# A change to a kernel

A Trainium2 kernel in raw Bass. Each change is traced through the code before it is run; then its result is given, and at the end why.

## The inputs

From the reference program:

~~~python
kernel_name = 'mk_seq_preln_d1_jaxref_r8_23dd58'
~~~

The reference program's inputs, by name, type and shape:

~~~text
L0_attn_hidden: float32 [8, 512, 128]
L0_attn_w_norm_in: float32 [128]
L0_attn_w_in_proj: float32 [128, 1544]
L0_attn_conv_w: float32 [256, 1, 4]
L0_attn_conv_b: float32 [256]
L0_attn_w_dt: float32 [8, 256]
L0_attn_b_dt: float32 [256]
L0_attn_A_log: float32 [8]
L0_attn_D: float32 [8]
L0_attn_w_norm_out: float32 [256]
L0_attn_w_out_proj: float32 [256, 128]
L0_ffn_gate_w: float32 [128, 4]
L0_ffn_gate_b: float32 [4]
L0_ffn_sw1: float32 [2, 128, 512]
L0_ffn_sb1: float32 [2, 512]
L0_ffn_sw2: float32 [2, 512, 128]
L0_ffn_sb2: float32 [2, 128]
L0_ffn_rw1: float32 [4, 128, 512]
L0_ffn_rb1: float32 [4, 512]
L0_ffn_rw2: float32 [4, 512, 128]
L0_ffn_rb2: float32 [4, 128]
~~~

## The kernel

This version passes the check below. Parts that the changes do not touch are left out, as marked.

~~~python
from contextlib import ExitStack
import numpy as np
import concourse.bass as bass
from concourse import mybir
ALU = mybir.AluOpType
ACT = mybir.ActivationFunctionType
AX_X = mybir.AxisListType.X
F32 = mybir.dt.float32
F32R = mybir.dt.float32r
BF16 = mybir.dt.bfloat16
P = 128
NCH = 4
SEQ = NCH * P
DI = 256
NB = DI // P
NH = 8
NP = NH // 2
HD = DI // NH
NS = 64
NG = 6
NE = 4
NF = 4
NBLK = NG * NF
TAPS = 4
RING = 3
LAG = 2
CHUNKS_FROM = 12
# ... lines 28 to 32 left out
def nth(s, per, k):
    if isinstance(s, int) and s * per + k <= 0:
        return None
    return s * per + k
def is_seq(s, n):
    return isinstance(s, int) and s == n
def build(nc, a, out):
    n_seq = a["hidden"].shape[0]
    x_dram = a["hidden"].rearrange("s (c p) d -> s p c d", p=P)
    out_dram = out.rearrange("s (c p) d -> s p c d", p=P)
    with ExitStack() as ctx:
# ... lines 44 to 47 left out
        bank = [ctx.enter_context(nc.psum_tensor(f"bank{i}", [P, 512], F32)) for i in range(8)]
        HID = bank[0:2]
        FOUT = bank[2]
        TR = bank[3]
        MAIN = bank[4:8]
# ... lines 53 to 62 left out
        BT = sb("BT", [P, NP, SEQ])
        CT = sb("CT", [P, NP, SEQ])
# ... lines 65 to 77 left out
        conv_w = sb("conv_w", [P, NB, TAPS])
# ... lines 79 to 93 left out
        late = sb("late", [P, 2 * NG * 512])
        wf_raw = late[:].rearrange("p (a n f) -> p a n f", a=2, n=NG)
# ... lines 96 to 99 left out
        w1h = sb("w1h", [P, NG, 512], F32R)
        w1l = sb("w1l", [P, NG, 512], F32R)
        w2h = sb("w2h", [P, NG, NF, P], F32R)
        w2l = sb("w2l", [P, NG, NF, P], F32R)
# ... lines 104 to 114 left out
        xpad = sb("xpad", [P, NB, TAPS - 1 + SEQ])
# ... lines 116 to 124 left out
        btok = sb("btok", [P, NP * P])
        seg = sb("seg", [P, 2, NH, P])
        mg = sb("mg", [P, 2, NP, P])
        xw = sb("xw", [P, NP, 2, HD])
        grow = sb("grow", [P, 2, NP, P])
        CTe = sb("CTe", [P, NP, P])
        state = sb("state", [P, 2, NP, 2 * HD])
        state_m = sb("state_m", [P, NP, 2 * HD])
# ... lines 133 to 214 left out
        mg_ready = sem("mg_ready")
        xw_ready = sem("xw_ready")
        y_psum = sem("y_psum")
        s_psum = sem("s_psum")
        state_step = sem("state_step")
# ... lines 220 to 246 left out
        wbc_in = sem("wbc_in")
        hid_psum = sem("hid_psum")
        act_h_ready = sem("act_h_ready")
        act_l_ready = sem("act_l_ready")
        second_done = sem("second_done")
        shared_ready = sem("shared_ready")
        term_ready = sem("term_ready")
        acc_ready = sem("acc_ready")
        outT_psum = sem("outT_psum")
        out_ready = sem("out_ready")
        out_stored = sem("out_stored")
        block = ctx.enter_context(nc.Block())
        def made(s, j):
            if is_seq(s, 0):
                return nth(s, 14, ((j + 2) % 4 if j < 4 else j) + 1)
            return nth(s, 14, (25 - j if j > 11 else j) + 1)
        def bodies(eng, opening, body):
            opening()
            body(1, 0, None)
            body(2, 1, 0)
            with eng.Fori(3, n_seq - 1) as s:
                body(s, s - 1, s - 2)
            body(n_seq - 1, n_seq - 2, n_seq - 3)
            body(None, n_seq - 1, n_seq - 2)
            body(None, None, n_seq - 1)
        def sum_bank(s, b):
            return MAIN[3] if is_seq(s, n_seq - 1) and (b < 8 or b // 4 in (3, 5)) else FOUT
        def block_at(i, prev, older):
            q, b = (older, NBLK - LATE + i) if i < LATE else (prev, i - LATE)
            return None if q is None or i < 0 else (q, b)
        def at(k):
            return slice(k * P, (k + 1) * P)
        @block.sync
        def _(sp_eng):
            sp_eng.dma_start(x_in[:], x_dram[0]).then_inc(x_loaded, 16)
            for lo, hi, landed in ((256, 512, wx_in), (0, 256, wz_in), (512, 1536, wbc_w_in)):
                sp_eng.dma_start(w_raw[:, lo:hi], a["w_in_proj"][:, lo:hi]).then_inc(landed, 16)
            src = [a["sb1"].rearrange("n (b p) -> (n b) p", p=P), a["rb1"].rearrange("n (b p) -> (n b) p", p=P),
                   a["sb2"], a["rb2"], a["conv_b"].rearrange("(b p) -> b p", p=P), a["w_norm_out"].rearrange("(b p) -> b p", p=P)]
            r = 0
            for v in src:
                sp_eng.dma_start(rows[r:r + v.shape[0], :], v).then_inc(rows_in, 16)
                r += v.shape[0]
            sp_eng.dma_start(conv_w[:], a["conv_w"].rearrange("(b p) one k -> p b (one k)", p=P)).then_inc(conv_in, 16)
            sp_eng.dma_start(gb[:], a["gate_b"].partition_broadcast(P)).then_inc(small_in, 16)
            sp_eng.dma_start(gw[:], a["gate_w"]).then_inc(small_in, 16)
            sp_eng.dma_start(w_out_raw[:], a["w_out_proj"].rearrange("(b p) o -> p b o", p=P)).then_inc(small_in, 16)
            sp_eng.wait_ge(wbc_w_in, 16)
            sp_eng.dma_start(wf_raw[:, 0, 0:2, :], a["sw1"].rearrange("n d f -> d n f")).then_inc(wf1_in, 16)
            sp_eng.dma_start(wf_raw[:, 0, 2:6, :], a["rw1"].rearrange("n d f -> d n f")).then_inc(wf1_in, 16)
            sp_eng.dma_start(wf_raw[:, 1, 0:2, :].rearrange("p n (b o) -> p n b o", o=P),
                             a["sw2"].rearrange("n (b p) o -> p n b o", p=P)).then_inc(wf2_in, 16)
            sp_eng.dma_start(wf_raw[:, 1, 2:6, :].rearrange("p n (b o) -> p n b o", o=P),
# ... lines 300 to 312 left out
            def body(s, prev, older):
# ... lines 314 to 321 left out
                if s is not None:
                    if (v := nth(s, 8, 0)) is not None:
# ... lines 324 to 326 left out
                        sp_eng.wait_ge(state_step, nth(s, 8, 0))
# ... lines 328 to 341 left out
                if s is not None and not is_seq(s, n_seq - 1):
# ... lines 343 to 348 left out
                if prev is not None:
                    if (v := nth(prev, 4, 0)) is not None:
                        sp_eng.wait_ge(term_ready, v)
# ... lines 352 to 355 left out
                if s is not None:
# ... lines 357 to 360 left out
                    sp_eng.wait_ge(state_step, nth(s, 8, 3))
                    growth_rows(s, 3)
            opening()
            for s in range(1, n_seq):
                body(s, s - 1, s - 2 if s > 1 else None)
            body(None, n_seq - 1, n_seq - 2)
            body(None, None, n_seq - 1)
            sp_eng.wait_ge(out_stored, 16 * n_seq)
        @block.tensor
        def _(pe):
            mm = nc.tensor.matmul
            def split(dst, stat_h, stat_l, mov_h, mov_l):
                mm(dst, stat_h, mov_l, start=True, stop=False)
                mm(dst, stat_l, mov_h, start=False, stop=False)
                return mm(dst, stat_h, mov_h, start=False, stop=True)
            def keep_busy(dst, n):
                for _ in range(n):
                    mm(dst[:], w1h[:, 0, 0:P], w1h[:, 1, :], start=True, stop=True)
            def keep_busy_early(n):
                for _ in range(n):
                    mm(FOUT[:, 0:P], ident[:], ident[:], start=True, stop=True)
            def hn_transposes(s):
                if (v := nth(s, 3, 0)) is not None:
                    pe.wait_ge(btok_ready, v)
                for c in range(NCH):
                    pe.wait_ge(hn_ready, nth(s, 4, c + 1))
                    ins = nc.tensor.transpose(TR[:, at(c)], hn[:, c, :], ident[:])
                ins.then_inc(hnT_psum, 1)
            def proj(s, j):
                dst = MAIN[j % 4 if j > 1 else 1]
                if j == 1 and is_seq(s, 0):
                    dst = MAIN[0]
                    pe.wait_ge(cols_set, 2)
                pe.wait_ge(hTl_ready, nth(s, 1, 1))
                if is_seq(s, 0) and j in (2, 6):
                    pe.wait_ge(weights_set, 2 if j == 2 else 5)
                if j == 1 and not is_seq(s, 0):
                    pe.wait_ge(xpad_ready, nth(s, 2, 1))
                if j == 4 and (v := nth(s, 8, 0)) is not None:
                    pe.wait_ge(y_steps, v)
                if j == 0 and (v := nth(s, 8, 0)) is not None:
                    pe.wait_ge(state_step, v)
                if j == 2 and (v := nth(s, 4, 0)) is not None:
                    pe.wait_ge(x1_ready, v)
                if j in (4, 5):
                    pe.wait_ge(xpad_ready, nth(s, 2, 2))
                if j in (6, 7):
                    pe.wait_ge(dtv_ready, nth(s, 2, j - 5))
                if j in (8, 9):
                    pe.wait_ge(sz_ready, nth(s, 2, j - 7))
                if j >= 10:
                    dst = MAIN[j - 10]
                    last, per, k = ((b_third_ready, 1, 1), (b_ready, 3, 3), (xs_ready, 2, 1), (xs_ready, 2, 2))[j - 10]
                    pe.wait_ge(last, nth(s, per, k))
                    if j == 12 and not is_seq(s, 0):
                        pe.wait_ge(lneg_ready, nth(s, 1, 1))
                if j < 2:
                    ins = split(dst[:], wh[:, X0 + j * P:X0 + (j + 1) * P], wl[:, X0 + j * P:X0 + (j + 1) * P], hTh[:], hTl[:])
                elif j < 4:
                    for k in range(2):
                        c = 2 * (j - 2) + k
                        ins = split(dst[:, k * DI:(k + 1) * DI], hTh[:, at(c)], hTl[:, at(c)], wh[:, DT0:DT0 + DI], wl[:, DT0:DT0 + DI])
                elif j < 6:
                    k = Z0 + (j - 4) * P
                    ins = split(dst[:], wh[:, k:k + P], wl[:, k:k + P], hTh[:], hTl[:])
                else:
                    k = B0 + (j - 6) * P
                    ins = split(dst[:], wh[:, k:k + P], wl[:, k:k + P], hTh[:], hTl[:])
                ins.then_inc(proj_psum, 1)
            def x_tokens(s, i):
# ... lines 431 to 433 left out
                for j in range(2):
                    for b in range(NB):
                        ins = nc.tensor.transpose(MAIN[2 + i][:, at(2 * j + b)], yT[:, b, at(2 * i + j)], ident[:])
                ins.then_inc(xtok_psum, 1)
            def lcs(s):
                if is_seq(s, 0):
# ... lines 440 to 443 left out
                sums = FOUT if is_seq(s, 0) else MAIN[2]
                mm(sums[:, 0:32], upto[:], dta[:, :, 0:NH], start=True, stop=True)
                mm(sums[:, P:2 * P], dta[:].rearrange("p c q -> p (c q)"), upto[:], start=True, stop=True).then_inc(lcs_psum, 1)
            def b_tokens(s, c, prev, older):
                if c == 0:
# ... lines 449 to 454 left out
                    if is_seq(s, 0):
                        pe.wait_ge(gfold_set, 1)
                else:
                    pe.wait_ge(btok_ready, nth(s, 3, c))
                for n in range(NP):
                    ins = nc.tensor.transpose(TR[:, at(n)], BT[:, n, at(c)], ident[:])
                ins.then_inc(btok_psum, 1)
            def gram(s, c, prev):
                if c == 0:
                    pe.wait_ge(c_ready, nth(s, 1, 1))
                    pe.wait_ge(c2_ready, nth(s, 3, 3))
                    if prev is not None:
                        pe.wait_ge(gT_ready, nth(prev, 1, 1))
                else:
                    pe.wait_ge(mg_ready, nth(s, 8, 2 * c))
                for n in range(NP):
                    for hf in range(2):
                        q = slice(NS * hf, NS * hf + NS)
                        ins = mm(MAIN[2 + hf][:, at(n)], BT[q, n, at(c)], CT[q, n, at(c)], start=True, stop=True)
                        if n == NP - 1:
                            ins.then_inc(g_psum, 1)
            def y_product(s, c):
                if c > 0:
                    pe.wait_ge(state_step, nth(s, 8, (2, 5, 8)[c - 1]))
                if c < NCH - 1:
                    pe.wait_ge(btok_ready, nth(s, 3, c + 1))
                    pe.wait_ge(xw_ready, nth(s, 6, 2 * c + 2))
                    for n in range(NP):
                        ins = mm(MAIN[1][:, n * 64:(n + 1) * 64], btok[:, at(n)], xw[:, n, :, :].rearrange("p t d -> p (t d)"),
                                 start=True, stop=True)
                    ins.then_inc(s_psum, 1)
                if c > 0:
                    pe.wait_ge(y_steps, nth(s, 8, 2 * c))
                    pe.wait_ge(cte_ready, nth(s, 3, c))
                for b in range(NB):
                    if c > 0:
                        for q in range(4):
                            n, t = 2 * b + q // 2, q % 2
                            mm(MAIN[0][HD * q:HD * q + HD, at(b)], state[:, (c - 1) % 2, n, HD * t:HD * t + HD], CTe[:, n, :],
                               start=True, stop=False)
                    if b == 0:
                        pe.wait_ge(mg_ready, nth(s, 8, 2 * c + 2))
                    for q in range(4):
                        h = 4 * b + q
                        ins = mm(MAIN[0][HD * q:HD * q + HD, at(b)], xs[:, c, h * HD:(h + 1) * HD], mg[:, h % 2, h // 2, :],
                                 start=c == 0, stop=True)
                ins.then_inc(y_psum, 1)
            def square_rows(s):
                if is_seq(s, n_seq - 1):
                    pe.wait_ge(btok_ready, nth(s, 3, 3))
                for b in range(NB):
                    for c in range(NCH):
                        if b == 0:
                            pe.wait_ge(sq_ready, nth(s, 4, c + 1))
                        ins = mm(TR[32 * c:32 * c + 32, 0:P], ones[:, 0:32], sq[:, b, at(c)], start=(b == 0), stop=(b == NB - 1))
                ins.then_inc(sqT_psum, 1)
            def sum_squares(s):
                pe.wait_ge(sqT_ready, nth(s, 1, 1))
                mm(TR[:, 2 * P:2 * P + NCH], sqT[:], ident[:].rearrange("p (c q) -> p c q", c=NCH)[:, :, 0], start=True, stop=True)\
                    .then_inc(ssq_psum, 1)
            def out_projection(s, c):
# ... lines 516 to 518 left out
                for b in range(NB):
                    ins = mm(MAIN[2][:, at(c)], yT[:, b, at(c)], w_out[:, b, :], start=(b == 0), stop=(b == NB - 1))
                if c == NCH - 1:
                    ins.then_inc(o_psum, 1)
            def f_transposes(s, prev):
                for c in range(NCH):
                    pe.wait_ge(fn_ready, nth(prev, 4, c + 1))
                    ins = nc.tensor.transpose(TR[:, at(c)], fn[:, c, :], ident[:])
                ins.then_inc(fT_psum, 1)
            def gate(prev):
                pe.wait_ge(fTl_ready, nth(prev, 1, 1))
                for c in range(NCH):
                    k = 2 * c * NE
                    mm(TR[:, k:k + 2 * NE], fTh[:, at(c)], gwhl[:], start=True, stop=False)
                    ins = mm(TR[:, k:k + NE], fTl[:, at(c)], gwh, start=False, stop=True)
                ins.then_inc(gate_psum, 1)
            def g_transposes(s, prev):
# ... lines 536 to 538 left out
                nc.tensor.transpose(MAIN[2][:, 0:P], kept[:].rearrange("p c q -> p (c q)"), ident[:]).then_inc(gT_psum, 1)
            def first(prev, b):
                if is_seq(prev, 0) and b == 0:
                    pe.wait_ge(w1l_set, NG)
                g, k = divmod(b, NF)
                if (v := nth(prev, NBLK, b - 1)) is not None:
# ... lines 545 to 547 left out
                split(HID[b % 2][:], w1h[:, g, at(k)], w1l[:, g, at(k)], fTh[:], fTl[:]).then_inc(hid_psum, 1)
            def second(prev, b):
# ... lines 550 to 552 left out
                last = is_seq(prev, n_seq - 1)
                if b == 0 and last:
                    pe.wait_ge(mg_ready, nth(prev, 8, 8))
                if b == (8 if last else 0):
                    if (v := nth(prev, 4, 0)) is not None:
                        pe.wait_ge(term_ready, v)
                if b == (12 if last else 8):
                    pe.wait_ge(shared_ready, nth(prev, 1, 1))
                if b in ((16, 20) if last else (12, 16, 20)):
                    pe.wait_ge(term_ready, nth(prev, 4, b // 4 - (3 if last else 2)))
                dst = sum_bank(prev, b)
                r = b % RING
                pe.wait_ge(act_l_ready, nth(prev, NBLK, b + 1))
                if is_seq(prev, 0) and k == 0:
                    pe.wait_ge(w2l_set, g + 1)
                mm(dst[:], w2h[:, g, k, :], act_l[:, r, :], start=begins, stop=False)
                mm(dst[:], w2l[:, g, k, :], act_h[:, r, :], start=False, stop=False)
                mm(dst[:], w2h[:, g, k, :], act_h[:, r, :], start=False, stop=ends).then_inc(second_done, 1)
            def fold_gate():
# ... lines 572 to 574 left out
                mm(TR[:, 0:NE], center[:], gw[:], start=True, stop=True).then_inc(gfold_psum, 1)
            def fold_weights(g):
# ... lines 577 to 580 left out
                mm(HID[g % 2][:], center[:], wf_raw[:, 0, g, :], start=True, stop=False)
            def fold_bias(g):
                if g == 0:
                    pe.wait_ge(cols_set, 2)
                for k in range(NF):
                    b = g * NF + k
                    ins = mm(HID[g % 2][:, at(k)], b1_mean[:, b:b + 1].to_broadcast([P, P]), ident[:], start=False, stop=k == NF - 1)
                ins.then_inc(fold_psum, 1)
            def out_transposes(prev, older):
# ... lines 590 to 594 left out
                for c in range(NCH):
                    ins = nc.tensor.transpose(TR[:, at(c)], acc[:, at(c)], ident[:])
                ins.then_inc(outT_psum, 1)
            def scan_part(s, prev, older, i):
# ... lines 599 to 618 left out
                if i >= CHUNKS_FROM:
                    c, step = divmod(i - CHUNKS_FROM, 3)
                    if step == 0 and c < NCH - 1:
                        b_tokens(s, c, prev, older)
                    if step == 1:
                        gram(s, c, prev)
                        if c == NCH - 1 and not is_seq(s, n_seq - 1):
                            proj(s + 1, 0)
                    if step == 2:
                        y_product(s, c)
                        if c == NCH - 2 and not is_seq(s, n_seq - 1):
                            hn_transposes(s + 1)
            def body(s, prev, older):
                for i in range(NBLK):
                    if s is None and prev is not None and 0 < i <= LATE:
                        keep_busy(MAIN[0], 4)
                    if is_seq(s, 1) and i < 3:
# ... lines 636 to 653 left out
                    if prev is None and i < LAG:
                        second(older, NBLK - LATE - LAG + i)
                if prev is not None and s is not None:
                    second(prev, NBLK - LATE - 2)
                    second(prev, NBLK - LATE - 1)
                if s is not None:
                    scan_end(s)
            def scan_end(s):
# ... lines 662 to 666 left out
                if not is_seq(s, n_seq - 1):
                    proj(s + 1, 1)
            def opening():
# ... lines 670 to 672 left out
                nc.tensor.transpose(MAIN[1][0:NH, 0:P], wdt_col[:], ident[:]).then_inc(wdtT_psum, 1)
                pe.wait_ge(wdtT_set, 1)
                pe.wait_ge(wdt_in, 16)
                mm(MAIN[2][:, 0:DI], wdtT[:], w_dt[:], start=True, stop=True).then_inc(wdt_psum, 1)
# ... lines 677 to 679 left out
                nc.tensor.transpose(MAIN[0][:, 0:34], rows[:], ident[0:34, 0:34]).then_inc(cols_psum, 1)
# ... lines 681 to 714 left out
        def _(act):
            def w2_high(n):
                if n == 0:
                    act.wait_ge(wf2_in, 2 * 16)
                nc.scalar.copy(w2h[:, n].rearrange("p b o -> p (b o)"), wf_raw[:, 1, n, :]).then_inc(w2h_set, 1)
            def w1_high(g):
                act.wait_ge(fold_psum, g + 1)
                nc.scalar.copy(w1h[:, g, :], HID[g % 2][:]).then_inc(w1h_set, 1)
# ... lines 723 to 727 left out
            def x_copy(s, b):
                act.wait_ge(proj_psum, made(s, b))
                nc.scalar.copy(xpad[:, b, TAPS - 1:], MAIN[0 if b == 1 and is_seq(s, 0) else 1][:]).then_inc(xpad_ready, 1)
# ... lines 731 to 733 left out
            def silu_z(s, b):
# ... lines 735 to 737 left out
                nc.scalar.activation(szT[:, b, :], MAIN[b][:], ACT.Silu).then_inc(sz_ready, 1)
# ... lines 739 to 743 left out
            def b_copy(s, b):
                act.wait_ge(proj_psum, made(s, b + 6))
                nc.scalar.copy(BT[:, b, :], MAIN[(b + 2) % 4][:]).then_inc(b_third_ready if b == 2 else b_ready, 1)
            def c_copy(s, b):
                act.wait_ge(proj_psum, made(s, b + 10))
                nc.scalar.copy(CT[:, b, :], MAIN[b][:]).then_inc(c2_ready, 1)
            def xs_copy(s, i):
                act.wait_ge(xtok_psum, nth(s, 2, i + 1))
                nc.scalar.copy(xs[:, 2 * i:2 * i + 2, :].rearrange("p c d -> p (c d)"), MAIN[2 + i][:]).then_inc(xs_ready, 1)
# ... lines 753 to 760 left out
            def chunk_decays(s):
                act.wait_ge(lcs_psum, nth(s, 1, 1))
                sums = FOUT if is_seq(s, 0) else MAIN[2]
# ... lines 764 to 767 left out
            def relu(prev, b):
                act.wait_ge(hid_psum, nth(prev, NBLK, b + 1))
                if (v := nth(prev, NBLK, b + 1 - RING)) is not None:
# ... lines 771 to 777 left out
            def shared_out(prev):
                act.wait_ge(second_done, nth(prev, NBLK, 8))
# ... lines 780 to 782 left out
            def decays(s, c, hf):
# ... lines 784 to 787 left out
                for n in range(NP):
                    ins = nc.scalar.activation(decay(c)[:, hf, n, :], decay(c)[:, hf, n, :], ACT.Exp,
                                               bias=lneg[:, c, 2 * n + hf:2 * n + hf + 1])
                ins.then_inc(decay_ready, 1)
            def btok_copy(s, c):
                act.wait_ge(btok_psum, nth(s, 3, c + 1))
                nc.scalar.copy(btok[:], TR[:]).then_inc(btok_ready, 1)
            def growth(s, c):
                act.wait_ge(grow_in[c % 2], nth(s, 32, 32) if c == 2 else nth(s, 64, 32 if c == 1 else 64))
                nc.scalar.activation(grow[:, c % 2].rearrange("p n l -> p (n l)"), grow[:, c % 2].rearrange("p n l -> p (n l)"), ACT.Exp)\
                    .then_inc(grow_ready, 1)
            def squares(s, c):
# ... lines 800 to 802 left out
                nc.scalar.activation(sq[:, :, at(c)], yT[:, :, at(c)], ACT.Square).then_inc(sq_ready, 1)
            def scan_part(s, i):
                if i == 2:
                    nc.scalar.preload_act_table_set("silu_and_others")
                if i == 3:
                    silu_z(s, 0)
                    silu_x(s, 0)
                if i == 4:
                    silu_z(s, 1)
                    b_copy(s, 0)
                    b_copy(s, 1)
                    silu_x(s, 1)
                if i == 7:
                    c_copy(s, 1)
                if i == 8:
                    chunk_decays(s)
                    c_copy(s, 3)
                if i == 9:
                    c_copy(s, 2)
                if i >= CHUNKS_FROM:
                    c, step = divmod(i - CHUNKS_FROM, 3)
                    if step == 0 and c < NCH - 1:
                        btok_copy(s, c)
                        if c == 1:
                            growth(s, 2)
                    if step == 1:
                        if c > 0:
                            squares(s, c - 1)
                        if c == NCH - 2:
                            growth(s, c + 1)
                        if c == NCH - 1 and not is_seq(s, n_seq - 1):
                            x_copy(s + 1, 0)
                    if step > 0 and c < NCH - 1:
                        decays(s, c + 1, step - 1)
                    if step == 2 and c == 0:
                        growth(s, 1)
                    if step == 2 and c == NCH - 2 and not is_seq(s, n_seq - 1):
                        hT(s + 1)
            def body(s, prev, older):
                for i in range(NBLK):
                    if prev is not None and i == LATE - 1:
                        fT(prev)
                    if s is not None:
                        scan_part(s, i)
                    if is_seq(s, 1) and i < 3:
                        w1_high(i + 3)
                    if prev is not None and i == (9 if s is not None else 11):
                        keep_x1(prev, older)
                    if s is not None and i == 6:
                        b_copy(s, 3)
                    if new := block_at(i, prev, older):
                        relu(*new)
                    if s is not None and i == 6:
                        xs_copy(s, 0)
                        xs_copy(s, 1)
                    if s is not None and i in (10, 11):
                        decays(s, 0, i - 10)
                    if s is not None and i == 4:
                        nc.scalar.preload_act_table_set("natural_log_exp_and_others")
                        softplus(s)
                    if prev is not None and i == 6:
                        gate_exps(prev)
                    if prev is not None and i == 7 + LATE + LAG:
                        shared_out(prev)
                if s is not None:
                    scan_end(s)
            def scan_end(s):
                squares(s, NCH - 1)
                act.wait_ge(sqT_psum, nth(s, 1, 1))
                if (v := nth(s, 1, 0)) is not None:
                    act.wait_ge(ssq_psum, v)
                nc.scalar.copy(sqT[:], TR[:, 0:P]).then_inc(sqT_ready, 1)
                if not is_seq(s, n_seq - 1):
                    x_copy(s + 1, 1)
            def opening():
# ... lines 878 to 889 left out
                nc.scalar.copy(wdtT[:], MAIN[1][0:NH, 0:P]).then_inc(wdtT_set, 1)
# ... lines 891 to 893 left out
                nc.scalar.copy(wh[:, DT0:DT0 + DI], MAIN[2][:, 0:DI]).then_inc(wdth_set, 1)
# ... lines 895 to 899 left out
                nc.scalar.mul(cols[:, 0:24], MAIN[0][:, 0:24], 1.0 / P).then_inc(cols_set, 1)
                nc.scalar.copy(cols[:, 24:34], MAIN[0][:, 24:34]).then_inc(cols_set, 1)
                act.wait_ge(alog_in, 16)
                nc.scalar.activation(a_exp[:], a_log[:], ACT.Exp).then_inc(a_exp_set, 1)
                x_copy(0, 0)
                x_copy(0, 1)
                softplus(0)
                nc.scalar.preload_act_table_set("silu_and_others")
                silu_z(0, 0)
                silu_z(0, 1)
                b_copy(0, 0)
                b_copy(0, 1)
                silu_x(0, 0)
                b_copy(0, 2)
                b_copy(0, 3)
                chunk_decays(0)
                silu_x(0, 1)
                nc.scalar.preload_act_table_set("natural_log_exp_and_others")
                for b in (1, 2, 3):
                    c_copy(0, b)
                w1_high(0)
                decays(0, 0, 0)
                decays(0, 0, 1)
                for i in range(CHUNKS_FROM, NBLK):
                    c, step = divmod(i - CHUNKS_FROM, 3)
                    scan_part(0, i)
                    if step == 1 and c < NCH - 1:
                        if c < 2:
                            w1_high(c + 1)
                        w2_high(2 * c)
                        w2_high(2 * c + 1)
                act.wait_ge(cols_set, 2)
                nc.scalar.activation(b2sh[:], b2s[:, 0:1], ACT.Identity, bias=b2s[:, 1:2]).then_inc(b2_set, 1)
                act.wait_ge(b2_set, 1)
                nc.scalar.mul(b2sum[:], b2sh[:], 0.5).then_inc(b2_set, 1)
                act.wait_ge(b2_set, 2)
                scan_end(0)
            bodies(act, opening, body)
        @block.vector
        def _(dve):
            v_ = nc.vector
            def w_low(to, col, n, done):
                dve.wait_ge(wh_set, done)
                v_.scalar_tensor_tensor(wl[:, to:to + n], w_raw[:, col:col + n], wn_in[:], f(wh[:, to:to + n]), ALU.mult, ALU.subtract)\
                    .then_inc(weights_set, 1)
            def gate_sums():
                dve.wait_ge(gfold_psum, 1)
                v_.scalar_tensor_tensor(gw_f[:], gb[:], 1.0 / P, TR[:, 0:NE], ALU.mult, ALU.add).then_inc(gfold_set, 1)
            def split_small():
                dve.wait_ge(gfold_set, 1)
                v_.tensor_copy(gwh, gw_f[:]).then_inc(gwh_set, 1)
                dve.wait_ge(gwh_set, 1)
                v_.tensor_tensor(gwl, gw_f[:], f(gwh), ALU.subtract).then_inc(gwl_set, 1)
                for b in range(NB):
                    v_.tensor_scalar(w_out[:, b, :], w_out_raw[:, b, :], wn_out[:, b:b + 1], None, ALU.mult).then_inc(w_out_set, 1)
                dve.wait_ge(gwl_set, 1)
# ... lines 956 to 959 left out
            def xs_copy(s, i):
                dve.wait_ge(xtok_psum, nth(s, 2, i + 1))
                v_.tensor_copy(xs[:, 2 * i:2 * i + 2, :].rearrange("p c d -> p (c d)"), MAIN[2 + i][:]).then_inc(xs_ready, 1)
# ... lines 963 to 990 left out
            def conv(s, b, taps):
                for k in taps:
                    done = TAPS * b + k
                    if k == 0:
                        dve.wait_ge(xpad_ready, nth(s, 2, b + 1))
                        v_.tensor_scalar(cv[:, b, :], xpad[:, b, 0:SEQ], conv_w[:, b, 0:1], conv_b[:, b:b + 1], ALU.mult, ALU.add)\
                            .then_inc(conv_step, 1)
                    else:
                        dve.wait_ge(conv_step, nth(s, 8, done))
                        v_.scalar_tensor_tensor(cv[:, b, :], xpad[:, b, k:k + SEQ], conv_w[:, b, k:k + 1], cv[:, b, :],
                                                ALU.mult, ALU.add).then_inc(conv_step, 1)
            def dt_add(s, i):
                dve.wait_ge(proj_psum, made(s, i + 2))
                v_.tensor_tensor(dtv[:, 2 * i:2 * i + 2, :], MAIN[2 + i][:].rearrange("p (c d) -> p c d", c=2),
# ... lines 1005 to 1015 left out
                                 a_neg[:].unsqueeze(1).to_broadcast([P, NCH, NH]), ALU.mult).then_inc(dt_steps, 1)
            def third_b_copy(s):
                dve.wait_ge(proj_psum, made(s, 8))
                v_.tensor_copy(BT[:, 2, :], MAIN[0][:]).then_inc(b_third_ready, 1)
            def c_copy(s, b):
                dve.wait_ge(proj_psum, made(s, b + 10))
                v_.tensor_copy(CT[:, b, :], MAIN[b][:]).then_inc(c_ready, 1)
            def attend(s, c, step):
                if step == 1:
                    for hf in range(2):
                        dve.wait_ge(g_psum, nth(s, 8, 2 * c + hf + 1))
                        dve.wait_ge(decay_masked, nth(s, 8, 2 * c + hf + 1))
                        if hf == 0 and (v := nth(s, 4, c)) is not None:
                            dve.wait_ge(y_psum, v)
                        v_.tensor_tensor(mg[:, hf], MAIN[2 + hf][:].rearrange("p (n l) -> p n l", n=NP), decay(c)[:, hf], ALU.mult)\
                            .then_inc(mg_ready, 1)
                if step == 2:
                    if c < NCH - 1:
                        first = (0, 2, 5)[c]
                        if c > 0:
                            dve.wait_ge(grow_ready, nth(s, 3, c))
                            v_.tensor_tensor(state_m[:], state[:, (c - 1) % 2], grow[:, c % 2, :, P - 1:P].to_broadcast([P, NP, 2 * HD]),
                                             ALU.mult).then_inc(state_step, 1)
                            dve.wait_ge(state_step, nth(s, 8, first + 1))
                            first += 1
                        dve.wait_ge(s_psum, nth(s, 3, c + 1))
                        own = MAIN[1][:, 0:256].rearrange("p (n d) -> p n d", n=NP)
                        for t in range(2):
                            q, d = slice(64 * t, 64 * t + 64), slice(HD * t, HD * t + HD)
                            if c == 0:
                                v_.tensor_copy(state[q, c % 2, :, d], own[q, :, d]).then_inc(state_step, 1)
                            else:
                                v_.tensor_tensor(state[q, c % 2, :, d], own[q, :, d], state_m[q, :, d], ALU.add).then_inc(state_step, 1)
                        dve.wait_ge(state_step, nth(s, 8, first + 2))
                    dve.wait_ge(y_psum, nth(s, 4, c + 1))
                    if c == 0:
                        dve.wait_ge(xT_ready, nth(s, 2, 2))
                    for b in range(NB):
                        v_.scalar_tensor_tensor(yT[:, b, at(c)], yT[:, b, at(c)], d_col[:, b:b + 1], MAIN[0][:, at(b)],
                                                ALU.mult, ALU.add).then_inc(y_steps, 1)
                    dve.wait_ge(y_steps, nth(s, 8, 2 * c + 2))
                    v_.tensor_tensor(yT[:, :, at(c)], yT[:, :, at(c)], szT[:, :, at(c)], ALU.mult).then_inc(yz_ready, 1)
            def mean_square(s):
                dve.wait_ge(ssq_psum, nth(s, 1, 1))
                v_.tensor_scalar(msq[:], TR[:, 2 * P:2 * P + NCH], 1.0 / DI, RMS_EPS, ALU.mult, ALU.add).then_inc(msq_ready, 1)
            def add_residual(prev):
                dve.wait_ge(o_psum, nth(prev, 1, 1))
                dve.wait_ge(rstd_ready, nth(prev, 1, 1))
                if (v := nth(prev, 1, 0)) is not None:
                    dve.wait_ge(x1_kept_ready, v)
                for c in range(NCH):
                    v_.scalar_tensor_tensor(x1[:, c, :], MAIN[2][:, at(c)], rstd[:, c:c + 1], xr[:, c, :], ALU.mult, ALU.add)\
                        .then_inc(x1_ready, 1)
            def norm2(prev, older):
# ... lines 1070 to 1073 left out
                if older is not None:
                    act_low(older, NBLK - LATE)
# ... lines 1076 to 1099 left out
            def top_two(prev):
                def step(k):
# ... lines 1102 to 1104 left out
                step(1)
                v_.reciprocal(gsum[:], gsum[:]).then_inc(gate_steps, 1)
                step(2)
                v_.tensor_tensor(gw_n[:], gexp[:], gsum[:].unsqueeze(2).to_broadcast([P, NCH, NE]), ALU.mult).then_inc(gate_steps, 1)
                step(3)
# ... lines 1110 to 1113 left out
                step(5)
# ... lines 1115 to 1117 left out
                step(6)
                v_.tensor_tensor(above[:], above[:], level[:], ALU.max).then_inc(gate_steps, 1)
                step(7)
                v_.tensor_reduce(rank[:], above[:].rearrange("p c e j -> p (c e) j"), AX_X, ALU.add).then_inc(gate_steps, 1)
                step(8)
                v_.scalar_tensor_tensor(kept[:, :, 0:NE], rank[:].rearrange("p (c e) -> p c e", e=NE), 1.5, gw_n[:],
                                        ALU.is_lt, ALU.mult).then_inc(gate_kept, 1)
            def gT_copy(prev):
# ... lines 1126 to 1128 left out
                v_.tensor_copy(gT[:], MAIN[2][:, 0:P]).then_inc(gT_ready, 1)
            def act_low(prev, b):
                r = b % RING
                dve.wait_ge(act_h_ready, nth(prev, NBLK, b + 1))
                v_.scalar_tensor_tensor(act_l[:, r, :], HID[b % 2][:], 0.0, f(act_h[:, r, :]), ALU.max, ALU.subtract)\
                    .then_inc(act_l_ready, 1)
            def routed_out(prev, e):
                dve.wait_ge(second_done, nth(prev, NBLK, 12 + 4 * e))
# ... lines 1137 to 1139 left out
                v_.scalar_tensor_tensor(term.rearrange("p (c t) -> p c t", c=NCH), sum_bank(prev, 8 + 4 * e)[:].rearrange("p (c t) -> p c t", c=NCH),
                                        b2r[:, e:e + 1], wbc[:, :, e, :], ALU.add, ALU.mult).then_inc(term_ready, 1)
            def last_term(prev):
                dve.wait_ge(term_ready, nth(prev, 4, 4))
# ... lines 1144 to 1151 left out
            def scan_part(s, i):
                last = is_seq(s, n_seq - 1)
# ... lines 1154 to 1165 left out
            def body(s, prev, older):
                for i in range(NBLK):
# ... lines 1168 to 1181 left out
                    if older is not None and i == 3 + LAG:
                        routed_out(older, 3)
                        if is_seq(older, n_seq - 1):
# ... lines 1185 to 1193 left out
                    if is_seq(s, 1) and i == 0:
# ... lines 1195 to 1197 left out
                    if is_seq(s, 1) and i in (1, 2):
                        w1_low(i + 3)
                    if s is not None:
# ... lines 1201 to 1203 left out
                        if i == 2:
                            conv(s, 1, (0,))
                        if i == 3:
                            conv(s, 1, (1, 2, 3))
                            dt_clamp(s)
                        if not is_seq(s, n_seq - 1):
                            if i == NBLK - 4:
                                hT_low(s + 1)
                            if i == NBLK - 2:
                                conv(s + 1, 0, (0, 1))
                            if i == NBLK - 1:
                                conv(s + 1, 0, (2, 3))
                    if older is not None and is_seq(older, n_seq - 1) and i == 1:
# ... lines 1217 to 1221 left out
            def opening():
# ... lines 1223 to 1227 left out
                v_.tensor_tensor(wl[:, DT0:DT0 + DI], MAIN[2][:, 0:DI], f(wh[:, DT0:DT0 + DI]), ALU.subtract).then_inc(weights_set, 1)
# ... lines 1229 to 1233 left out
                dt_add(0, 0)
                dt_add(0, 1)
                dt_clamp(0)
                dve.wait_ge(a_exp_set, 1)
                v_.tensor_scalar(a_neg[:], a_exp[:], -1.0 / HD, None, ALU.mult).then_inc(a_neg_set, 1)
                dve.wait_ge(conv_in, 16)
                dve.wait_ge(cols_set, 2)
                conv(0, 0, range(TAPS))
                dve.wait_ge(a_neg_set, 1)
                dt_decay(0)
                conv(0, 1, range(TAPS))
                xs_copy(0, 0)
                xs_copy(0, 1)
                gate_sums()
                c_copy(0, 0)
                residual(0)
                split_small()
                dve.wait_ge(d_in, 8 * 16)
                for i in range(CHUNKS_FROM, NBLK):
                    c, step = divmod(i - CHUNKS_FROM, 3)
                    if step == 0 and c < 3:
                        w1_low(c)
                    scan_part(0, i)
                    if i == NBLK - 4:
                        hT_low(1)
                    if i == NBLK - 2:
                        conv(1, 0, (0, 1))
                    if i == NBLK - 1:
                        conv(1, 0, (2, 3))
                mean_square(0)
            bodies(dve, opening, body)
        @block.gpsimd
        def _(pool):
            g = nc.gpsimd
            def w2_low(n):
                pool.wait_ge(w2h_set, n + 1)
                g.tensor_tensor(w2l[:, n].rearrange("p b o -> p (b o)"), wf_raw[:, 1, n, :],
                                f(w2h[:, n].rearrange("p b o -> p (b o)")), ALU.subtract).then_inc(w2l_set, 1)
            def rsqrt1(s):
                pool.wait_ge(ln1_v, nth(s, 2, 2))
                g.tensor_tensor(rs1[:].rearrange("p a c -> p (a c)"), v1[:].rearrange("p a c -> p (a c)"), half[:], ALU.pow)\
                    .then_inc(ln1_rs, 1)
            def opening():
                for t, v in ((ident, 0.0), (half, -0.5), (state, 0.0)):
                    g.memset(t[:], v).then_inc(zeros_set, 1)
                g.memset(xpad[:, :, 0:TAPS - 1], 0.0).then_inc(zeros_set, 1)
                pool.wait_ge(zeros_set, 4)
                g.affine_select(out=ident[:], in_=ident[:], pattern=[[-1, P]], compare_op=ALU.not_equal, fill=1.0, base=0,
                                channel_multiplier=1).then_inc(tables_set, 1)
                for t, v in ((ones[:], 1.0), (upto[:], 1.0), (turn[:], 0.0), (lower[:], 1.0), (center[:], -1.0 / P), (dta[:, :, NH:], 0.0), (kept[:, :, NE:], 0.0)):
                    g.memset(t, v).then_inc(zeros_set, 1)
                rsqrt1(0)
                pool.wait_ge(zeros_set, 11)
                g.affine_select(out=upto[:], in_=upto[:], pattern=[[1, P]], compare_op=ALU.is_ge, fill=0.0, base=0,
# ... lines 1288 to 1292 left out
                for i in range(CHUNKS_FROM, NBLK):
                    c, step = divmod(i - CHUNKS_FROM, 3)
                    if step == 0:
# ... lines 1296 to 1300 left out
                    if step == 2 and c < 2:
                        w2_low(c)
# ... lines 1303 to 1309 left out
            def grown(s, c):
# ... lines 1311 to 1316 left out
                g.tensor_tensor(CTe[:], CT[:, :, at(c)], grow[:, c % 2], ALU.mult).then_inc(cte_ready, 1)
            def weigh(s, c):
                for hf in range(2):
                    if c == 0 and hf == 0:
                        pool.wait_ge(xs_ready, nth(s, 2, 2))
                    pool.wait_ge(decay_ready, nth(s, 8, 2 * c + hf + 1))
                    if c < NCH - 1:
                        if hf == 0 and (v := nth(s, 3, c)) is not None:
                            pool.wait_ge(s_psum, v)
                        g.tensor_tensor(xw[:, :, hf, :], xs[:, c, :].rearrange("p (n t d) -> p n t d", n=NP, t=2)[:, :, hf, :],
                                        decay(c)[:, hf, :, P - 1:P].to_broadcast([P, NP, HD]), ALU.mult).then_inc(xw_ready, 1)
                    else:
                        g.tensor_tensor(turn[:, hf:hf + 1], xs[:, c, 0:1], half[:, 0:1], ALU.mult)
                    g.affine_select(out=decay(c)[:, hf, :, 0:P - 1], in_=decay(c)[:, hf, :, 0:P - 1], pattern=[[0, NP], [1, P - 1]],
                                    compare_op=ALU.is_ge, fill=0.0, base=0, channel_multiplier=-1).then_inc(decay_masked, 1)
            def add_term(prev, e):
                pool.wait_ge(term_ready, nth(prev, 4, e + 1))
                if e == 0:
                    pool.wait_ge(shared_ready, nth(prev, 1, 1))
                else:
                    pool.wait_ge(acc_ready, nth(prev, 4, e))
                g.tensor_tensor(acc, acc, term, ALU.add).then_inc(acc_ready, 1)
            def body(s, prev, older):
                last = is_seq(s, n_seq - 1)
                if prev is not None:
                    rsqrt2(prev)
                if is_seq(s, 1):
                    pool.wait_ge(fn_ready, NCH)
                    for n in range(2, NG):
                        w2_low(n)
                if older is not None:
                    add_term(older, 2 if is_seq(older, n_seq - 1) else 3)
                for i in range(CHUNKS_FROM, NBLK):
                    c, step = divmod(i - CHUNKS_FROM, 3)
                    if s is not None and step == 0:
                        weigh(s, c)
                        if c > 0:
                            grown(s, c)
                    if s is not None and i == 16 and not last:
                        rsqrt1(s + 1)
                    if prev is not None and i in (16 + LAG, 19 + LAG):
                        add_term(prev, (i - 15 - LAG) // 4)
                if prev is not None and s is not None:
                    add_term(prev, 2)
                if s is not None:
                    rsqrt_y(s)
            bodies(pool, opening, body)
_INS = ["hidden", "w_norm_in", "w_in_proj", "conv_w", "conv_b", "w_dt", "b_dt", "A_log", "D", "w_norm_out", "w_out_proj"]
_FFN = ["gate_w", "gate_b", "sw1", "sb1", "sw2", "sb2", "rw1", "rb1", "rw2", "rb2"]
def kernel(**inputs):
    import concourse.bacc as _bacc
    from concourse import mybir as _mybir
    from concourse.bass_utils import run_bass_kernel_spmd as _run
    nc = _bacc.Bacc("TRN2", target_bir_lowering=False, num_devices=1)
    arrays, args = {}, {}
    for name in ["L0_attn_" + n for n in _INS] + ["L0_ffn_" + n for n in _FFN]:
        v = np.ascontiguousarray(inputs[name])
        arrays[name + "_dram"] = v
        args[name.split("_", 2)[2]] = nc.dram_tensor(name + "_dram", v.shape, _mybir.dt.from_np(v.dtype), kind="ExternalInput").ap()
    out = nc.dram_tensor("out_dram", inputs["L0_attn_hidden"].shape, _mybir.dt.float32, kind="ExternalOutput").ap()
    build(nc, args, out)
    r = _run(nc, [arrays], core_ids=[0])
    return r.results[0]["out_dram"]
~~~

## The check

Each version is built for the chip and then run in the instruction-level simulator with its race detector on. The run must end, and the outputs must be finite and agree with the reference within bounds. A version can fail by a data race, a semaphore race, a deadlock, NaN or inf, wrong values, a read of memory that it has not written, or a refusal by the build. The simulator fills memory that was never written with NaN and refuses most reads of bytes that still belong to an earlier tile.

## Change 1, to the kernel above

~~~diff
--- before.py
+++ after.py
@@ -270,7 +270,9 @@
             body(None, n_seq - 1, n_seq - 2)
             body(None, None, n_seq - 1)
         def sum_bank(s, b):
-            return MAIN[3] if is_seq(s, n_seq - 1) and (b < 8 or b // 4 in (3, 5)) else FOUT
+            if is_seq(s, n_seq - 1):
+                return MAIN[3] if b < 8 or b // 4 in (3, 5) else FOUT
+            return MAIN[1] if b // 4 == 2 else FOUT
         def block_at(i, prev, older):
             q, b = (older, NBLK - LATE + i) if i < LATE else (prev, i - LATE)
             return None if q is None or i < 0 else (q, b)
@@ -398,8 +400,8 @@
                     pe.wait_ge(xpad_ready, nth(s, 2, 1))
                 if j == 4 and (v := nth(s, 8, 0)) is not None:
                     pe.wait_ge(y_steps, v)
-                if j == 0 and (v := nth(s, 8, 0)) is not None:
-                    pe.wait_ge(state_step, v)
+                if j == 0 and (v := nth(s, 4, -7)) is not None:
+                    pe.wait_ge(term_ready, v)
                 if j == 2 and (v := nth(s, 4, 0)) is not None:
                     pe.wait_ge(x1_ready, v)
                 if j in (4, 5):
@@ -480,7 +482,7 @@
                     pe.wait_ge(btok_ready, nth(s, 3, c + 1))
                     pe.wait_ge(xw_ready, nth(s, 6, 2 * c + 2))
                     for n in range(NP):
-                        ins = mm(MAIN[1][:, n * 64:(n + 1) * 64], btok[:, at(n)], xw[:, n, :, :].rearrange("p t d -> p (t d)"),
+                        ins = mm(MAIN[0][:, 256 + n * 64:320 + n * 64], btok[:, at(n)], xw[:, n, :, :].rearrange("p t d -> p (t d)"),
                                  start=True, stop=True)
                     ins.then_inc(s_psum, 1)
                 if c > 0:
@@ -1039,7 +1041,7 @@
                             dve.wait_ge(state_step, nth(s, 8, first + 1))
                             first += 1
                         dve.wait_ge(s_psum, nth(s, 3, c + 1))
-                        own = MAIN[1][:, 0:256].rearrange("p (n d) -> p n d", n=NP)
+                        own = MAIN[0][:, 256:512].rearrange("p (n d) -> p n d", n=NP)
                         for t in range(2):
                             q, d = slice(64 * t, 64 * t + 64), slice(HD * t, HD * t + HD)
                             if c == 0:
~~~

### Trace

1. The diff, in order.
 - `sum_bank`: for sequences other than the last, blocks 8 to 11 move from FOUT (bank 2) to MAIN[1] (bank 5). The last sequence keeps its mapping.
 - `proj`, j == 0: the wait on `state_step` at 8s becomes a wait on `term_ready` at 4s-7.
 - `y_product`: the state product moves from MAIN[1] columns 0:256 to MAIN[0] (bank 4) columns 256:512.
 - `attend`: `own` follows to MAIN[0][:, 256:512].

2. Operands. n = 0 writes 256:320 and n = 3 writes 448:512, so the product ends at column 512, inside one 2 KiB bank. `own` covers the same 256 columns as n = 4, d = 64. Shapes and engines are legal, and each read column has a writer under the new name.

3. Does the expert sum in MAIN[1] meet older contents? With s = 1, prev = 0, MAIN[1] last held projection 11, read by `c_copy(s, 1)`. `gram(s, 0)` at i = 13 waits `c2_ready` at 3s+3, which includes that copy. Block 8 has to come after shared block 7. The value of LATE and the dispatch lines are left out, but `shared_out` at `7 + LATE + LAG`, together with `routed_out(older, 3)` at `3 + LAG`, suits LATE = 4. Block 8 is then at i = 14, after `gram`. On that placement the old copy is ordered first.

4. Does `proj(s + 1, 0)` at i = 22 overwrite the sum early? For sequence 2 the threshold is 4*2-7 = 1, the first `routed_out` of sequence 0. For sequence 3 it is 5, the first term of sequence 1. For sequence 1 it is -3, so `nth` gives None, and no expert sum exists yet. The new threshold names the correct reader.

5. Does dropping the `state_step` wait expose the state product? It no longer lies in MAIN[1]. The next chunk's product still waits `state_step` at 8s+2, 8s+5, 8s+8. Later, projection 4 into MAIN[0] waits `y_steps`, which DVE raises after its state reads. Reuse of columns 256:512 is ordered.

6. Do start flags spoil a sum? A start clears bits for the bank in the written quadrants. The four state products finish before any y matmul of that chunk. For c > 0, each b issues its starts per quadrant, then its additions; the b = 1 starts come after b = 0 is complete. In-order matmuls leave the numbers correct.

7. May DVE read `own` while PE writes y? Take c = 0. PE issues the products, `ins.then_inc(s_psum, 1)`, then only `pe.wait_ge(mg_ready, nth(s, 8, 2 * c + 2))`, value 2 for sequence 0. DVE raises `mg_ready` to 2 in step 1, before step 2 waits `s_psum` at 1 and copies from MAIN[0][:, 256:512]. Once `s_psum` is 1 and `mg_ready` is 2, both sides are free: PE writes MAIN[0] columns 0:256 over four quadrants, and DVE reads partitions 0:64, then 64:128, of that same bank. PE waits no `state_step` until chunk 1, and DVE waits `y_psum` only after the state copies. Nothing orders the pair.

8. Are disjoint columns enough? The Trainium skill's PSUM page says a TensorE write and a VectorE read in one bank and quadrant collide even at disjoint columns, and that the hardware raises an error instead of arbitrating. Previously the read was in bank 5 and the y writes in bank 4, so the pair was harmless. It now shares bank 4.

9. Middle trip, c = 1. The product waits `state_step` at 2, `btok_ready` at 2 and `xw_ready` at 4. None follows DVE's chunk-0 y reads of MAIN[0][:, at(b)], because `y_steps` at 2 is awaited only after the products. A second unordered bank sharing opens there. For c = 1 and 2 the y matmuls can also run while DVE adds `own`. At c = 3 there is no state product, so this conflict ends.

10. Waits and counts. The replacement `term_ready` needs `routed_out` of the sequence two back, which depends on `second_done` of block 11, issued earlier on PE under the placement in step 3. No cycle is seen, and semaphore totals are unchanged.

11. Weighing. Byte ranges and arithmetic remain sound. The fault met first is the MAIN[0] bank conflict in chunk 0 of sequence 0, with the same unordered pair on every schedule. The forecast is a PSUM bank race; the remaining doubt is whether the detector treats disjoint columns of one bank as a conflict.

Verdict before the run: it fails with a data race (chance of passing: 14 in 100).

### Result

The version failed with a data race.

~~~text
PsumBankConflict: PSUM bank conflict (core 0): PE WRITE(bank4) and the earlier DVE READ(bank4) both use PSUM bank 4, partitions 0-31, and nothing orders them: the earlier instruction is DVE instruction #54 and engine PE is only synchronized with DVE instructions through #53.
Prior Instruction I-4303 : DVE TensorCopy wait:S[s_psum]>=1 out=[dt.float32@state_set:[[512, 64], [64, 4], [1, 32]]] in=[dt.float32@bank4_set+256:[[512, 64], [64, 4], [1, 32]]]  update:S[state_step]++1
Current Instruction I-535 :  PE Matmult wait:S[mg_ready]>=2 out=[dt.float32@bank4_set:[[512, 32], [1, 128]]] in=[dt.float32@mg_set:[[1024, 128], [1, 128]], dt.float32@xs_set:[[1024, 128], [1, 32]]] start_tensor_calc=True stop_tensor_calc=True tile_size=(128, 32) tile_position=(0, 0) 
~~~

## Trying a fix

Step 7 found this pair: I-4303 is DVE's `own` copy from `bank4_set+256`, I-535 the PE y matmul after `mg_ready` 2. Step 9 adds the middle trips. The state product needs a bank without y; TR, then MAIN[1] after the expert read, avoids making y wait within its own step.

~~~diff
--- before.py
+++ after.py
@@ -274,4 +274,6 @@
                 return MAIN[3] if b < 8 or b // 4 in (3, 5) else FOUT
             return MAIN[1] if b // 4 == 2 else FOUT
+        def state_bank(c):
+            return MAIN[1] if c == NCH - 2 else TR
         def block_at(i, prev, older):
             q, b = (older, NBLK - LATE + i) if i < LATE else (prev, i - LATE)
@@ -401,4 +403,6 @@
                 if j == 4 and (v := nth(s, 8, 0)) is not None:
                     pe.wait_ge(y_steps, v)
+                if j == 0 and (v := nth(s, 8, 0)) is not None:
+                    pe.wait_ge(state_step, v)
                 if j == 0 and (v := nth(s, 4, -7)) is not None:
                     pe.wait_ge(term_ready, v)
@@ -459,4 +463,5 @@
                 else:
                     pe.wait_ge(btok_ready, nth(s, 3, c))
+                    pe.wait_ge(state_step, nth(s, 8, (2, 5)[c - 1]))
                 for n in range(NP):
                     ins = nc.tensor.transpose(TR[:, at(n)], BT[:, n, at(c)], ident[:])
@@ -482,6 +487,8 @@
                     pe.wait_ge(btok_ready, nth(s, 3, c + 1))
                     pe.wait_ge(xw_ready, nth(s, 6, 2 * c + 2))
+                    if c == NCH - 2 and (v := nth(s, 4, -3)) is not None:
+                        pe.wait_ge(term_ready, v)
                     for n in range(NP):
-                        ins = mm(MAIN[0][:, 256 + n * 64:320 + n * 64], btok[:, at(n)], xw[:, n, :, :].rearrange("p t d -> p (t d)"),
+                        ins = mm(state_bank(c)[:, n * 64:(n + 1) * 64], btok[:, at(n)], xw[:, n, :, :].rearrange("p t d -> p (t d)"),
                                  start=True, stop=True)
                     ins.then_inc(s_psum, 1)
@@ -1042,5 +1049,5 @@
                             first += 1
                         dve.wait_ge(s_psum, nth(s, 3, c + 1))
-                        own = MAIN[0][:, 256:512].rearrange("p (n d) -> p n d", n=NP)
+                        own = state_bank(c)[:, 0:256].rearrange("p (n d) -> p n d", n=NP)
                         for t in range(2):
                             q, d = slice(64 * t, 64 * t + 64), slice(HD * t, HD * t + HD)
~~~

For chunks 0 and 1, `btok_ready` orders ACT's TR copy before the product, and `state_step` at 2 or 5 orders DVE's read before the next transposes. Chunk 2 enters MAIN[1] after `term_ready` at 4s-3 and leaves it before the next x projection through `state_step`. The totals stay. Left-out TR users and dispatch order could still bring a conflict or a deadlock, but the placements inferred in the trace make both unlikely. Chance of passing: 80 in 100.

The patched version passed the check.

The pass confirms that the patched version has no conflict the check can find; it was not run on a chip. The patch cures the fault: state products leave bank 4, and waits guard their new banks. It gives up the change's place for them. PE now waits `state_step` before the transposes of chunks 1 and 2. The choice of TR and of chunk 2's bank rested partly on left-out lines, and no hunk was tested alone.

## Why change 1 failed

The deciding rule comes from the Trainium skill's page "PSUM — Partial Sum Buffer": two engines in one bank and quadrant collide even at disjoint columns. Before the change the state products and the y products had separate banks, so DVE's read of `own` and PE's y matmuls needed no wait between them.

On a chip the harm comes when the accesses overlap: the page reports `PSUM_COLLISION`, status 1004, and mostly wrong data for colliding readers. How often they overlap was not measured.

The trace in hindsight. The forecast was right, and steps 7 and 8 decided it.

One detail of step 5 is false: "The next chunk's product still waits `state_step` at 8s+2, 8s+5, 8s+8". State products exist only for c < 3, so those of chunks 1 and 2 wait 8s+2 and 8s+5; 8s+8 precedes chunk 3's y matmuls.

Steps 3 and 10 rested on LATE = 4, inferred from printed offsets because its definition is left out.

The result settles step 11's doubt about disjoint columns. The further bank-4 pairs of step 9 were not reached by the failing run. The patched version lacks them, since its state products and `own` use TR in chunks 0 and 1 and MAIN[1] in chunk 2.

To carry over. When a matmul result moves into free columns of a PSUM bank that another product uses, see that waits, direct or through other engines, order every pair of accesses by two different engines in that bank and quadrant, reads and writes alike, even where the columns are disjoint.
